# A change to a kernel

A Trainium2 kernel in raw Bass. Each change is traced through the code before it is run; then its result is given, and at the end why.

## The inputs

From the reference program:

~~~python
kernel_name = 'mk_vit_tower_cls_d1_tok_img1024_r4_669928'
~~~

The reference program's inputs, by name, type and shape:

~~~text
x: float32 [32, 256, 256, 1]
cls_tok: float32 [1, 1, 256]
L0_tok_Wa: float32 [1024, 1]
L0_tok_ba: float32 [1]
L0_tok_Wd1: float32 [3072, 3]
L0_tok_bd1: float32 [3]
L0_tok_Wd2: float32 [12288, 3]
L0_tok_bd2: float32 [3]
L0_tok_Wd3: float32 [49152, 3]
L0_tok_bd3: float32 [3]
L0_attn_R: float32 [256, 256]
L0_ffn_gate_w: float32 [8, 256]
L0_ffn_ln_gamma: float32 [256]
L0_ffn_ln_beta: float32 [256]
L0_ffn_fc1s: float32 [8, 1024, 256]
L0_ffn_b1s: float32 [8, 1024]
L0_ffn_fc2s: float32 [8, 256, 1024]
L0_ffn_b2s: float32 [8, 256]
~~~

## The kernel

This version passes the check below. Parts that the changes do not touch are left out, as marked.

~~~python
from contextlib import ExitStack
import concourse.bass as bass
from concourse import mybir
ALU = mybir.AluOpType
ACT = mybir.ActivationFunctionType
AX_X = mybir.AxisListType.X
F32 = mybir.dt.float32
F32R = mybir.dt.float32r
BF16 = mybir.dt.bfloat16
F16 = mybir.dt.float16
I32 = mybir.dt.int32
P = 128
NB = 32
HB = 16
NH = 2
D = 256
NT = 257
NE = 8
NF = 1024
KTOK = NB * NT // NE
NJ = 10
# ... lines 22 to 27 stand in the diff
EPS = 1e-5
MASKED = -1.0e9
PARTS = ((0, 0), (0, 1), (1, 0))
ROUNDS = 12
# ... lines 32 to 34 left out
for _name, _n in [("ident", P), ("same", P), ("before", P), ("causal", P),
                  ("sign", 3), ("slot", 9), ("batch", 1), ("diag", CG), ("pick", NJ), ("fold", P), ("mixed", 4 * CG), ("blocks", P),
                  ("owner", 5), ("rep1", P), ("rep2", P), ("rep3", 2 * P), ("levels", 5 * ROUNDS + 3)]:
# ... lines 38 to 40 left out
def build_program(nc, x, cls_tok, Wa, ba, Wd1, bd1, Wd2, bd2, Wd3, bd3, R, gate_w, gate_wT, gamma, beta,
                  fc1T, b1, fc2T, b2, b2T, const, out, debug=None):
    ctx = ExitStack()
    with ctx:
        def sb(name, shape, dt=F32):
            return ctx.enter_context(nc.sbuf_tensor(name, shape, dt))
        def sem(name):
            return ctx.enter_context(nc.semaphore(name))
        rows = nc.dram_tensor("rows", [NB * NT, DG], F32).ap()
        out_rows = out.rearrange("b t d -> (b t) d")
        bank = [ctx.enter_context(nc.psum_tensor(f"bank{i}", [P, 512], F32)) for i in range(8)]
        Zb, Hb, Tb, Rb, Sb, Pb, Ab0, Ab1 = bank
        Ab = [Ab0, Ab1]
# ... lines 54 to 95 left out
        mm2 = sb("mm2", [P, 2])
# ... lines 97 to 124 left out
        def sb(name, shape, dt=F32):
            return phase.enter_context(nc.sbuf_tensor(name, shape, dt))
# ... lines 127 to 130 left out
        def cut(n):
            a[0] += n
            assert a[0] <= 10816, a[0]
            return ARENA[:, a[0] - n:a[0]]
        WP = cut(NH * D * NJ).rearrange("p (h c j) -> p h c j", h=NH, c=D)
        wp_end = a[0]
        bsum = [{lv: cut((D >> lv) * 3) for lv in (1, 2, 3)} for _ in range(NH)]
        band = {lv: cut(3 * (D >> lv) * 3).rearrange("p (k m) -> p k m", k=3) for lv in (1, 2, 3)}
        bandA = cut(32)
        Xc = [cut(NH * D).rearrange("p (h c) -> p h c", h=NH) for _ in range(2)]
        L1 = cut(NH * 128).rearrange("p (h c) -> p h c", h=NH)
        late, a[0] = a[0], wp_end
        I2 = cut(NH * 64).rearrange("p (h c) -> p h c", h=NH)
        I1 = cut(NH * 128).rearrange("p (h c) -> p h c", h=NH)
        OP = [cut(LEAF * P).rearrange("p (g m) -> p g m", g=LEAF) for _ in range(2)]
        Ex = [cut(NH * DG).rearrange("p (h c) -> p h c", h=NH) for _ in range(2)]
        assert a[0] <= late - 2 * NH * D - NH * 128
# ... lines 148 to 154 stand in the diff
        hc = [sb(f"hc{i}", [P, NH, D]) for i in range(4)]
        gwb = sb("gwb", [P, NE, D])
        clsb = sb("clsb", [P, D])
        ET = [sb(f"ET{i}", [P, 2, NT]) for i in range(2)]
        GT = [sb(f"GT{i}", [P, 2, NE + NT]) for i in range(2)]
        H1 = [sb(f"H1{i}", [P, NH, D]) for i in range(4)]
# ... lines 161 to 171 left out
        TUG = sb("TUG", [P, NB, NH, NE])
        TEG = sb("TEG", [P, NB, NH, NE])
# ... lines 174 to 181 left out
        CX = sb("CX", [P, DG])
        ch = sb("ch", [P, DG])
# ... lines 184 to 189 left out
        WH = [[ctx.enter_context(nc.sbuf_tensor(f"w{l}{'hl'[i]}{eh}", [P, k, n], F32R)) for i in range(2)]
              for l, k, n in ((1, 2, NF), (2, 8, D)) for eh in range(2)]
# ... lines 192 to 194 left out
        raw = ctx.enter_context(nc.sbuf_tensor("raw", [P, 2 * NF], F32))
# ... lines 196 to 198 left out
        ob = [ctx.enter_context(nc.sbuf_tensor(f"ob{i}", [P, D], F32)) for i in range(3)]
        yg = [ctx.enter_context(nc.sbuf_tensor(f"yg{i}", [P, 9, DG], F32)) for i in range(2)]
        names = """ld_const ld_x0 ld_x1 ld_x2 ld_x3 ld_par ld_band0 ld_band1 ld_band2 ld_band3 ld_bias ld_cls cvt wp wp_part wp_v rep lg_mm lg_m lg_r z_mm z_c z_e bw_t bw_c w8_mm w8 wide
# ... lines 202 to 208 stand in the diff
            if not isinstance(count, int) or count > 0:
                eng.wait_ge(s[name], count)
        def apart(eng):
            eng.nop(nofuse=True)
# ... lines 213 to 225 left out
        def spread_blocks(ops, m):
            blocks = OB[:, bass.ds(m.n, 1), :].rearrange("p b (g k) -> p (b g) k", k=CG)
# ... lines 228 to 233 left out
        def steps(eng, emit, ahead=1):
# ... lines 235 to 237 left out
            for k in range(HEAD):
                emit(*images(0, k, True))
            with eng.Fori(HEAD // UNROLL, TAIL // UNROLL) as i:
                for k in range(UNROLL):
                    emit(*images(i, k, False))
            for k in range(TAIL, NB + LAG):
                emit(*images(0, k, True))
        class Job:
            def __init__(self, el, k):
                self.k, self.el, self.eh, self.c = k % 6, el + k // 6, k // 3 % 2, k % 3
                self.q, self.j, self.p = self.el * 2 + self.eh, el * 6 + k, k % 2
                self.e = self.q
                self.half, self.group = (self.q // 4, self.q % 4) if isinstance(self.q, int) else (1, self.q - 4)
                self.q_next = not (isinstance(self.q, int) and self.q == NE - 1)
                self.t0, self.t1 = CHUNKS[self.c]
# ... lines 253 to 260 stand in the diff
        OT_AT, OB_AT = (2, 4, 6), (3, 5, 7)
        TURN_AT, HIGH_AT, LOW_AT, BACK_AT = 3, 4, 5, 6
        WHIGH_AT = (1, 3)
        def flat(weights, half):
            return weights[:, :, :].rearrange("p a b -> p (a b)")[:, half * NF:(half + 1) * NF]
        def second(prev, f):
            cut = CUT[3 if prev.c < 2 else 2]
            return [(n // len(TERMS), n % len(TERMS)) for n in range(cut[f - 1] if f else 0, cut[f])]
        def ring(job, f):
            return (job.k * 8 + f) % 3
        def spread(tiles, at, steps_):
            return [tile for i, tile in enumerate(tiles) if (i + 1) * steps_ // (len(tiles) + 1) == at]
        def back_bank(t):
# ... lines 274 to 282 stand in the diff
                last = isinstance(el, int) and el == 3
                emit(Job(el, k - 1) if k or not isinstance(el, int) or el else None, Job(el, k),
                     Job(el, k + 1) if not last or k < 5 else None,
                     [(Job(el, f), t) for f, t in tiles if not last])
            for k in range(6):
                one(0, k)
            with eng.Fori(1, 3) as el:
                for k in range(6):
                    one(el, k)
            for k in range(6):
                one(3, k)
            emit(Job(3, 5), None, None, [])
        block = ctx.enter_context(nc.Block())
        @block.sync
        def _(sp):
# ... lines 298 to 325 left out
            sp.dma_start(cls_rows[:, D:DG], vcls[0:NB, :]).then_inc(s["cls_st"], 16)
            out_img = out.rearrange("b t d -> b (t d)")
            rows_img = rows.rearrange("(b t) d -> b (t d)", b=NB)
            def emit(_t, _nxt, _a, _b, _c, _d, _e, m):
                if m:
                    dst = out_img[bass.ds(m.n, 1), D:].rearrange("b (h p d) -> p (b h) d", h=NH, p=P)
                    sp.wait_ge(s["base"], m.n + 1)
                    sp.dma_start(dst, Bs[m.p][:, :, :]).then_inc(s[f"base_st{m.p}"], 16)
                    dst = rows_img[bass.ds(m.n, 1), DG:].rearrange("b (h p d) -> p (b h) d", h=NH, p=P)[:, :, 0:D]
                    sp.wait_ge(s["yp"], m.n + 1)
                    sp.dma_start(dst, Yp[m.p][:, :, :]).then_inc(s[f"yp_st{m.p}"], 16)
# ... lines 337 to 351 left out
            sp.wait_ge(s["gt_v"], 2)
            for h in range(NH):
                sp.dma_start(vt[:, :, h, :], GL[:, :, h, :]).then_inc(s["vt_st"], 16)
# ... lines 355 to 364 left out
        def _(po):
# ... lines 366 to 372 left out
            def columns(m):
                after(po, "xc", m.n)
                after(po, "z_done", m.n - 1)
                xv = XS[:, :, :, bass.ds(m.n, 1), :].rearrange("p h g b c -> p h g (b c)")
# ... lines 377 to 379 left out
                g.tensor_tensor(dst[:, :, 128:256].rearrange("p h (g c) -> p h g c", c=CG // 2), x0, x1, ALU.subtract)
                po.wait_ge(s["xc_l"], m.n + 1)
                g.tensor_tensor(dst[:, :, 0:64], L1[:, :, 0::2], L1[:, :, 1::2], ALU.add)
                g.tensor_tensor(dst[:, :, 64:128], L1[:, :, 0::2], L1[:, :, 1::2], ALU.subtract).then_inc(s["xc"], 1)
            def operators(m):
# ... lines 385 to 402 stand in the diff
                if m:
                    po.wait_ge(s["st1"], m.n + 1)
                after(po, "base", t.n - LAG - 1)
                apart(po)
                g.tensor_scalar(A6[:, 0:4], st[:, 1:8:2], EPS, None, ALU.add)
                g.tensor_scalar(nm[t.p][:, :], st[:, 0:8:2], -1.0, None, ALU.mult)
                g.tensor_scalar(A6[:, 4:6], st[:, 5:8:2], 1.0 + EPS, EPS * EPS, ALU.mult, ALU.add)\
                    .then_inc(s["var"], 1)
                po.wait_ge(s["var"], t.n + 1)
                g.tensor_tensor(st[:, 8:14], A6[:, :], mhalf[:, :], ALU.pow).then_inc(s["pow"], 1)
                po.wait_ge(s["pow"], t.n + 1)
                apart(po)
                g.tensor_tensor(N6[t.p][:, 0:4], st[:, 8:12], nm[t.p][:, :], ALU.mult)
                g.tensor_tensor(N6[t.p][:, 4:6], st[:, 12:14], nm[t.p][:, 2:4], ALU.mult)
                g.tensor_scalar(O1[t.p][:, :], st[:, 10:12], 1.0, None, ALU.add).then_inc(s["nrm"], 1)
                g.tensor_copy(TST[:, bass.ds(t.n, 1), :].rearrange("p b k -> p (b k)"), st[:, :]).then_inc(s["tab"], 1)
                if not isinstance(t.n, int) or t.n < NB - 1:
                    if isinstance(t.n, int) and t.n == HEAD - 1:
                        po.wait_ge(s["w8"], 2)
                    operators(t.plus(1))
                if nxt:
                    columns(nxt)
                if isinstance(t.n, int) and t.n == 0:
                    po.wait_ge(s["cls_d"], 2)
                    g.tensor_tensor(cpw[:, 2:4], cpw[:, 0:2], mhalf[:, 0:2], ALU.pow).then_inc(s["cls_p"], 1)
                if isinstance(t.n, int) and t.n == 2:
                    for q in range(2, 4):
                        po.wait_ge(s[f"ld_x{q}"], 16)
# ... lines 431 to 435 left out
            operators(Step(0, 0))
            po.wait_ge(s["st_set"], 2)
            steps(po, emit, 2)
# ... lines 439 to 445 stand in the diff
                for half in range(2):
                    po.wait_ge(s[f"wld{half}"], (layer + 1) * 16)
                    g.tensor_copy(flat((w1s, w2s)[layer][0][0], half), raw[:, half * NF:(half + 1) * NF])\
                        .then_inc(s["whi"], 1)
                    low(0, 0, layer, half)
            tok = bass.IndirectOffsetOnAxis
            def gather(job, t):
                eh, m = job.eh, SLOTS[t]
                po.wait_ge(s["ixd"], job.q * 9 + t + 1)
                apart(po)
# ... lines 456 to 458 left out
            def keep_index(job):
                eh = job.eh
                if not isinstance(job.q, int) or job.q > 1:
                    for r in range(3):
                        po.wait_ge(s[f"scat{r}"], (job.q - 1) * 48)
                apart(po)
                g.tensor_copy(sidx[eh][:, 0:8], idx[eh][:, 0:8])
                g.tensor_copy(sidx[eh][0:SLOTS[8], 8:9], idx[eh][0:SLOTS[8], 8:9]).then_inc(s["idc"], 1)
            def scatter(job, t):
                m = SLOTS[t]
# ... lines 469 to 473 left out
                apart(po)
# ... lines 475 to 481 left out
            po.wait_ge(s["vt_st"], 32)
# ... lines 483 to 485 left out
            def emit(prev, cur, nxt, _tiles):
                split = nxt and cur.q_next and cur.c != 1
                far = Job(cur.el, cur.k + 2) if cur and (cur.q_next or cur.c == 0) else None
                if far and isinstance(far.q, int) and far.q == 0:
                    far = None
                tail = prev and prev.c == 2
                for u in range(3):
                    if prev and not tail:
                        scatter(prev, prev.t0 + u)
                    if far:
                        gather(far, far.t0 + u)
                    if split and u:
                        low(1 - cur.eh, cur.q + 1, cur.c // 2, u - 1)
                for u in range(3):
                    if tail:
                        scatter(prev, prev.t0 + u)
                if cur and cur.c == 1 and cur.q_next:
                    keep_index(Job(cur.el, cur.k + 2))
            jobs(po, emit)
        @block.scalar
        def _(act):
# ... lines 507 to 511 left out
            A = nc.scalar
# ... lines 513 to 518 left out
            def mix_exp(i):
                act.wait_ge(s["z_c"], 3 * i + 3)
                A.activation(z2[:, i, 1:NJ], z2[:, i, 1:NJ], ACT.Exp)
                A.activation(z2[:, i, 0:1], zz[:, i, 0:1], ACT.Exp, scale=-1.0).then_inc(s["z_e"], 1)
# ... lines 523 to 528 left out
            def base_rows(m, h):
                if h == 0:
                    after(act, f"base_st{m.p}", m.h * 16)
                half = A.activation(Bs[m.p][:, h, :], H1[m.r][:, h, :], ACT.Identity,
# ... lines 533 to 535 left out
            def emit(t, _nxt, _a, b, c, d, _e, m):
                if isinstance(t.n, int) and t.n == EARLY + 8:
                    act.wait_ge(s["gt_c"], 6)
                    A.activation(GM[:, 0:EARLY, :, :], GL[:, 0:EARLY, :, :], ACT.Tanh).then_inc(s["gt_t"], 1)
                if isinstance(t.n, int) and t.n == 2:
                    act.wait_ge(s["cls_d"], 3)
                    A.activation(cgl[:, :], cgl[:, :], ACT.Tanh).then_inc(s["cls_a"], 1)
                if isinstance(t.n, int) and t.n == 3:
                    act.wait_ge(s["lg_mm"], 2)
                    mix_exp(1)
                if c:
                    after(act, "sm", c.n - 1)
                    act.wait_ge(s["et"], c.n + 1)
                    A.activation(ET[c.p][:, :, 1:NT], Tb[:, :].rearrange("p (c t) -> p c t", c=2), ACT.Copy)\
# ... lines 550 to 562 stand in the diff
                if d:
                    after(act, "av", d.n - 1)
                    act.wait_ge(s["pt"], d.n + 1)
                    A.activation(PTS[d.p][:, :], Pb[:, 0:384], ACT.Copy).then_inc(s["pt_ev"], 1)
                if old:
                    base_rows(old, 1)
                if c:
                    act.wait_ge(s["er"], c.n + 1)
                    A.activation(GT[c.p][:, :, NE + 1:], Rb[:, :].rearrange("p (c t) -> p c t", c=2), ACT.Copy)\
                        .then_inc(s["er_ev"], 1)
                if b:
                    after(act, "av", b.n - 3)
                    act.wait_ge(s["nrm"], t.n + 1)
                    for h in range(NH):
                        last = A.activation(Ex[b.r][:, h, 0:D], hc[b.r][:, h, :], ACT.Identity,
                                            bias=N6[t.p][:, h:h + 1], scale=ST[t.p][:, 8 + h:9 + h])
                    last.then_inc(s["hcE"], 1)
                if m:
                    after(act, f"yp_st{m.p}", m.h * 16)
                    act.wait_ge(s["nrm"], t.n + 1)
                    for h in range(NH):
                        last = A.activation(Yp[m.p][:, h, :], H1[m.r][:, h, :], ACT.Identity,
# ... lines 585 to 593 left out
            A.activation(levelp, cst("levels"), ACT.Copy).then_inc(s["levels"], 1)
            def high(eh, q, layer, half):
                hi = (w1s, w2s)[layer][eh][0]
                act.wait_ge(s[f"wld{half}"], (q * 2 + layer + 1) * 16)
                A.activation(flat(hi, half), raw[:, half * NF:(half + 1) * NF], ACT.Copy).then_inc(s["whi"], 1)
            def high_rows(job):
                after(act, "hmm", (job.j - 1) * 8)
                for d in range(2):
                    act.wait_ge(s["yr"], job.j * 2 + d + 1)
                    A.activation(yT[job.p][0][:, d, 0:job.w], bank[2 + d][:, 0:job.w], ACT.Copy).then_inc(s["yhi"], 1)
            act.wait_ge(s["gt_c"], 12)
            A.activation(GM[:, EARLY:NB, :, :], GL[:, EARLY:NB, :, :], ACT.Tanh).then_inc(s["gt_t"], 1)
            A.activation(gelu0[:, :], GM[:, 0, 0, 0:1], ACT.Gelu_apprx_tanh)
            act.wait_ge(s["v_set"], 1)
# ... lines 608 to 616 left out
            def hidden(cur, f):
# ... lines 618 to 621 left out
                A.activation(h[:, 0:cur.w], h[:, 0:cur.w], ACT.Gelu_apprx_tanh,
                             bias=b1s[:, bass.ds(cur.e, 1), f]).then_inc(s["hact"], 1)
                act.wait_ge(s["hact"], n)
                A.activation(hT[cur.p][0][:, f, 0:cur.w], h[:, 0:cur.w], ACT.Copy).then_inc(s["hhi"], 1)
            def weighed(prev, t):
# ... lines 627 to 635 left out
                A.activation(ob[t % 3][0:m, :], src, ACT.Copy,
                             scale=yg[prev.eh][0:m, t, bass.ds(prev.e + D, 1)]).then_inc(s["omul"], 1)
            def emit(prev, cur, nxt, _tiles):
                for f in SLICES:
                    if cur:
                        hidden(cur, f)
                    if cur and cur.q_next and cur.c != 1 and f in WHIGH_AT:
                        high(1 - cur.eh, cur.q + 1, cur.c // 2, WHIGH_AT.index(f))
                    if nxt and f == HIGH_AT:
                        high_rows(nxt)
                    if prev and prev.c < 2 and f in OB_AT:
                        weighed(prev, prev.t0 + OB_AT.index(f))
                    if prev and prev.c == 2 and f == BACK_AT:
                        for t in range(prev.t0, prev.t1):
                            weighed(prev, t)
# ... lines 651 to 654 left out
        def _(pe):
# ... lines 656 to 729 left out
            def emit(t, _nxt, a, _b, c, d, _e, _m):
# ... lines 731 to 760 left out
                if d:
                    after(pe, "pt_ev", d.n)
                    pe.wait_ge(s["eg_ev"], d.n + 1)
                    pe.wait_ge(s["pexp"], d.n + 1)
                    for q, c0 in enumerate((1, 130, 258)):
                        last = T.transpose(Pb[:, q * P:(q + 1) * P], Pr[d.p][:, c0:c0 + P], ident)
                    last.then_inc(s["pt"], 1)
                if c:
                    keys(c, 1)
                if early and t.n == 3:
# ... lines 771 to 777 stand in the diff
                    T.matmul(Ab[1][:, 0:DG], PTS[d.p][:, 2 * P:3 * P], Ex[d.r][:, 1, :], start=False, stop=True)\
                        .then_inc(s["av"], 1)
                if c:
                    after(pe, "pexp", c.n)
                    pe.wait_ge(s["er_ev"], c.n + 1)
                    for h, (c0, w) in enumerate(((0, W0), (W0, W1))):
                        for j in range(2):
                            T.matmul(Sb[:, c0:c0 + w], ET[c.p][:, j, 1 + h * P:1 + (h + 1) * P], GT[c.p][:, j, 0:w],
                                     start=(j == 0), stop=False)
                        last = T.matmul(Sb[:, c0 + w - P:c0 + w], identb[:, :], causalb[:, :], start=False, stop=True)
# ... lines 788 to 790 left out
            steps(pe, emit)
            pe.wait_ge(s["vsp_t"], 2)
            for h in range(NH):
                for eh in range(2):
                    q = 2 * h + eh
                    last = T.transpose(bank[0][:, q * P:(q + 1) * P],
                                       GV[:, h, eh, :, :].rearrange("p e b -> p (e b)"), ident)
            last.then_inc(s["vsp"], 1)
            for r in range(ROUNDS):
                for eh in range(2):
                    after(pe, f"pass{eh}", r - 1)
                    total = bank[1 + 2 * eh + r % 2]
# ... lines 803 to 806 left out
                    T.matmul(total[:, 0:2], samen[:, :], cna[eh][:, :], start=False, stop=True).then_inc(s[f"thr{eh}"], 1)
            for eh in range(2):
                pe.wait_ge(s[f"pass{eh}"], ROUNDS - 1)
                total = bank[1 + 2 * eh + ROUNDS % 2]
                T.matmul(total[:, 0:2], cst("same"), kcol[:, 2:4], start=True, stop=False)
                pe.wait_ge(s[f"by_v{eh}"], ROUNDS + 1)
                T.matmul(total[:, 0:2], sameh[:, :], cnd[eh][:, :], start=False, stop=True).then_inc(s[f"thr{eh}"], 1)
            for eh in range(2):
                pe.wait_ge(s[f"pass{eh}"], ROUNDS + 1)
            def asked(half, total):
                pe.wait_ge(s["tk_c"], 2 * half + 1)
                T.matmul(total[:, 0:1], cst("same"), cgt[:, half:half + 1], start=True, stop=True)
                T.matmul(total[:, 1:2], cst("before"), tot[:, half:half + 1], start=True, stop=True).then_inc(s["tk_mm"], 1)
            def begun(half, total):
                pe.wait_ge(s["tk_c"], 2 * half + 2)
                T.matmul(total[:, 2:3], cst("before"), tot[:, half:half + 1], start=True, stop=True).then_inc(s["tk_mm"], 1)
            asked(0, bank[2])
            begun(0, bank[2])
            def place(job, t):
                n, m = job.q * 9 + t, SLOTS[t]
                split = isinstance(job.q, int) and job.q == 0
                if t == 0:
# ... lines 829 to 835 stand in the diff
                         stop=True).then_inc(s["smm"], 1)
            def turn(job):
                after(pe, "yt", job.j * 2)
                pe.wait_ge(s[f"gat{job.eh}{job.c}"], 48 * (job.el + 1))
                for d in range(2):
                    for t in range(job.t0, job.t1):
                        m, at = SLOTS[t], (t - job.t0) * P
                        last = T.transpose(bank[2 + d][:, at:at + m], yg[job.eh][0:m, t, d * P:(d + 1) * P],
                                           ident[0:m, 0:m])
                    last.then_inc(s["yt_t"], 1)
            def first(cur, f):
                after(pe, "hlo", cur.j * 8 + f - 2)
                if f == 2 and isinstance(cur.j, int) and cur.j == 0:
                    pe.wait_ge(s["smc"], 9)
                for n, (d, i, k) in enumerate((d, i, k) for d in range(2) for i, k in PARTS):
                    if f == 0 and n % 3 == 0:
                        pe.wait_ge(s["yt"], cur.j * 2 + d + 1)
                    last = T.matmul(Lb[ring(cur, f)][:, 0:cur.w], w1s[cur.eh][i][:, d, f * P:(f + 1) * P],
                                    yT[cur.p][k][:, d, 0:cur.w], start=(n == 0), stop=(n == 5))
# ... lines 855 to 878 left out
            def tail_back(prev):
                pe.wait_ge(s["oev"], prev.q * 2 + 2)
                for d in range(2):
                    for t in range(prev.t0, prev.t1):
                        m, at = SLOTS[t], (t - prev.t0) * P
                        last = T.transpose(back_bank(t)[0:m, d * P:(d + 1) * P], oT[:, d, at:at + m], ident)
                last.then_inc(s["obk"], 1)
            def emit(prev, cur, nxt, tiles):
                if cur:
                    if cur.c == 0:
                        for half in range(2):
                            pe.wait_ge(s[f"wlo{half}"], cur.q * 2 + 1)
                for f in SLICES:
                    if cur:
                        first(cur, f)
                    if prev:
                        if prev.c == 0 and f == 0:
                            for half in range(2):
                                pe.wait_ge(s[f"wlo{half}"], prev.q * 2 + 2)
                        for u, n in second(prev, f):
                            (token_term if prev.c < 2 else tail_term)(prev, u, n)
                        if prev.c == 2 and f == BACK_AT:
                            tail_back(prev)
                    if nxt and f == TURN_AT:
# ... lines 903 to 913 stand in the diff
                if t == 5:
                    turn(Job(0, 0))
            jobs(pe, emit)
        @block.vector
        def _(dve):
# ... lines 919 to 953 left out
            def link(ins):
                k[0] += 1
                ins.then_inc(s["cls_t2"], 1)
                dve.wait_ge(s["cls_t2"], k[0])
# ... lines 958 to 969 left out
            v.tensor_copy(junk[:, 0:1], CX[:, 0:1]).then_inc(s["cls_t"], 1)
# ... lines 971 to 1008 left out
            def mix_in(i):
# ... lines 1010 to 1014 left out
                v.tensor_tensor(three(z2[:, i, 1:NJ]), three(zz[:, i, 1:NJ]),
                                mx3[:, i, :].unsqueeze(2).to_broadcast([HB, 3, 3]), ALU.subtract).then_inc(s["z_c"], 1)
# ... lines 1017 to 1051 left out
            def gate_terms(b0, b1, n):
# ... lines 1053 to 1055 left out
                v.tensor_tensor(GL[:, im, :, :], TUG[:, im, :, :], wide(col(b0, b1, 14, 16), b0, b1), ALU.mult)\
                    .then_inc(s["gt_c"], 1)
                dve.wait_ge(s["gt_c"], n + 1)
                v.tensor_tensor(sd0[:, im, :], sd0[:, im, :], col(b0, b1, 8, 10, 1, 1), ALU.mult).then_inc(s["gt_c"], 1)
# ... lines 1060 to 1062 left out
                dve.wait_ge(s["gt_c"], n + 2)
                v.tensor_tensor(TEG[:, im, :, :], TEG[:, im, :, :], wide(sd0[:, im, :], b0, b1), ALU.mult)\
                    .then_inc(s["gt_c"], 1)
            def gate_sums(b0, b1, n):
                im = slice(b0, b1)
                dve.wait_ge(s["gt_c"], n + 3)
                v.tensor_tensor(GL[:, im, :, :], GL[:, im, :, :], TEG[:, im, :, :], ALU.add).then_inc(s["gt_c"], 1)
                dve.wait_ge(s["gt_c"], n + 4)
                v.tensor_tensor(GL[:, im, :, :], GL[:, im, :, :], GM[:, im, :, :], ALU.add).then_inc(s["gt_c"], 1)
            def gate_scaled(b0, b1, n):
                im = slice(b0, b1)
                dve.wait_ge(s["gt_c"], n + 5)
                v.tensor_tensor(GL[:, im, :, :], GL[:, im, :, :], wide(col(b0, b1, 10, 12), b0, b1), ALU.mult)\
                    .then_inc(s["gt_c"], 1)
            def gate_values(b0, b1, n):
                dve.wait_ge(s["gt_t"], n)
# ... lines 1079 to 1081 left out
                last.then_inc(s["vsp_t"], 1)
            def emit(t, _nxt, a, _b, c, d, _e, _m):
# ... lines 1084 to 1094 left out
                if isinstance(t.n, int) and t.n == EARLY + 6:
                    dve.wait_ge(s["tug"], EARLY)
                    dve.wait_ge(s["teg"], EARLY)
# ... lines 1098 to 1105 left out
                if a:
# ... lines 1107 to 1111 left out
                    v.tensor_tensor(I1[:, :, 1::2], I2[:, :, :], Z[:, :, 64:128], ALU.subtract).then_inc(s["inv"], 1)
                    dve.wait_ge(s["inv"], a.n + 1)
                    v.tensor_tensor(hc[a.r][:, :, 0::2], I1[:, :, :], Z[:, :, 128:256], ALU.add)
                    v.tensor_tensor(hc[a.r][:, :, 1::2], I1[:, :, :], Z[:, :, 128:256], ALU.subtract).then_inc(s["q"], 1)
# ... lines 1116 to 1121 left out
                    apart(dve)
# ... lines 1123 to 1128 left out
                    v.reciprocal(st[:, 14:16], rsm[d.p][:, :]).then_inc(s["rv"], 1)
                if early and t.n == 3:
                    mix_blocks(1)
# ... lines 1132 to 1140 stand in the diff
                    v.tensor_copy(Ex[c.r][:, :, D:DG],
                                  Sb[:, 0:NH * W0].rearrange("p (h e) -> p h e", h=NH)[:, :, 0:NE])\
                        .then_inc(s["eg_ev"], 1)
                    for h, (k0, k1) in enumerate(KEYS):
                        last = v.tensor_reduce(nmx[c.p][:, h:h + 1], Sb[:, k0:k1], AX_X, ALU.max, negate=True)
                    last.then_inc(s["nmax"], 1)
                if d:
                    after(dve, "base", d.n - 3)
# ... lines 1149 to 1155 stand in the diff
                if d:
                    dve.wait_ge(s["h1"], d.n + 1)
# ... lines 1158 to 1163 stand in the diff
                        last = v.bn_aggr(st[:, 4 + 2 * h:6 + 2 * h], bn1[:, h, :])
                    last.then_inc(s["st1"], 1)
                if early and t.n == 0:
# ... lines 1167 to 1171 left out
            steps(dve, emit)
            dve.wait_ge(s["tab"], NB + LAG)
            dve.wait_ge(s["tug"], NB)
            dve.wait_ge(s["teg"], NB)
# ... lines 1176 to 1179 left out
            for h in range(NH):
                v.tensor_scalar(GL[:, :, h, :], GM[:, :, h, :], 1.0, 0.5, ALU.add, ALU.mult).then_inc(s["gt_v"], 1)
            dve.wait_ge(s["vsp"], 1)
            last = v.tensor_copy(V[:, :, 1:NT].rearrange("p a (h t) -> p a h t", h=NH),
                                 bank[0][:, :].rearrange("p (h a t) -> p a h t", h=NH, a=2))
            last.then_inc(s["v_set"], 1)
            dve.wait_ge(s["v_set"], 1)
# ... lines 1187 to 1228 left out
            dve.wait_ge(s["levels"], 1)
# ... lines 1230 to 1239 left out
            def above(half):
                dve.wait_ge(s[f"tf{half}"], 1)
                v.tensor_scalar(ge[:, half, :], V[:, half, :], Tf[:, half:half + 1], None, ALU.is_gt, ALU.add,
                                accum_out=cgt[:, half:half + 1])
                v.tensor_scalar(eq[:, half, :], V[:, half, :], Tf[:, half:half + 1], None, ALU.is_equal, ALU.add,
                                accum_out=tot[:, half:half + 1]).then_inc(s["tk_c"], 1)
# ... lines 1246 to 1257 stand in the diff
            def ranked(half):
                link(v.tensor_tensor_scan(sc[:, half, :], one[:, :], ge[:, half, :], 0.0, ALU.mult, ALU.add))
                v.tensor_copy(tot[:, half:half + 1], sc[:, half, NT - 1:NT]).then_inc(s["tk_c"], 1)
            def slots(half):
                v.tensor_tensor(TB[:, half, 0:NT], sc[:, half, :], ge[:, half, :], ALU.subtract)
                v.tensor_copy(TB[:, half, NT:NT + 1], cst("batch"))
            def slots_of_images(half, total):
                h, n = slice(half, half + 1), slice(NT + 1, NT + 2)
                dve.wait_ge(s["tk_c"], 2 * half + 2)
                dve.wait_ge(s["tk_mm"], 2 * half + 2)
                v.tensor_tensor(fin[:, h], total[:, 2:3], tot[:, h], ALU.add)
                v.tensor_copy(beg[:, h], total[:, 2:3])
                link(v.tensor_copy(TB[:, half, n], total[:, 2:3]))
                link(v.tensor_copy(mm2[:, h], TB[:, half, n]))
                v.tensor_tensor(TB[:, half, NT + 2:NT + 3], beg[:, h], mm2[:, h], ALU.subtract)
                for e in range(2):
                    last = v.tensor_tensor((begM, finM)[e][:, :, half], (beg, fin)[e][:, h].to_broadcast([P, 5]),
                                           cst("owner"), ALU.mult)
                last.then_inc(s["tc"], 1)
# ... lines 1277 to 1283 stand in the diff
            s["ohu"] = sem("slots_begun")
            s["row"] = sem("row_chain")
            def one_hot(job, c0=0, c1=KTOK, begun="ohu", done="ohd"):
                after(dve, "smm", job.q * 9)
                v.tensor_scalar(ohu[:, c0:c1], iot[:, c0:c1], begM[:, bass.ds(job.group, 1), job.half], None, ALU.is_ge)\
                    .then_inc(s[begun], 1)
                dve.wait_ge(s[begun], job.q + 1)
                v.scalar_tensor_tensor(out=oh[:, c0:c1], in0=iot[:, c0:c1], scalar=finM[:, bass.ds(job.group, 1), job.half],
                                       in1=ohu[:, c0:c1], op0=ALU.is_lt, op1=ALU.mult).then_inc(s[done], 1)
            def place(job, t):
                m, n = SLOTS[t], job.q * 9 + t
                if t == 0:
                    if not isinstance(job.q, int) or job.q > 1:
                        for c in range(3):
                            dve.wait_ge(s[f"gat{job.eh}{c}"], 48 * job.el)
# ... lines 1299 to 1301 left out
                v.tensor_scalar(rk[0:m, t:t + 1], cst("slot")[0:m, t:t + 1], B[0:m, NT + 1:NT + 2], B[0:m, NT + 2:NT + 3],
                                ALU.subtract, ALU.subtract)
# ... lines 1304 to 1306 left out
                v.tensor_scalar(jk[0:m, :], B[0:m, 0:NT], rk[0:m, t:t + 1], None, ALU.is_le, ALU.add,
                                accum_out=pos[0:m, t:t + 1]).then_inc(s["smc"], 1)
                dve.wait_ge(s["smc"], n + 1)
                v.tensor_scalar(idx[job.eh][0:m, t:t + 1], pos[0:m, t:t + 1], rowf[0:m, t:t + 1], None, ALU.add)\
                    .then_inc(s["ixd"], 1)
# ... lines 1312 to 1318 left out
            def low_rows(job):
                for d in range(2):
                    dve.wait_ge(s["yhi"], job.j * 2 + d + 1)
                    v.tensor_tensor(yT[job.p][1][:, d, 0:job.w], bank[2 + d][:, 0:job.w],
                                    yT[job.p][0][:, d, 0:job.w], ALU.subtract).then_inc(s["yt"], 1)
            def low_hidden(cur, f):
                dve.wait_ge(s["hhi"], cur.j * 8 + f + 1)
                v.tensor_tensor(hT[cur.p][1][:, f, 0:cur.w], Lb[ring(cur, f)][:, 0:cur.w],
                                hT[cur.p][0][:, f, 0:cur.w], ALU.subtract).then_inc(s["hlo"], 1)
            def with_bias(prev, t):
                m = SLOTS[t]
                if t == 0:
                    dve.wait_ge(s[f"bld{prev.eh}"], (prev.el + 1) * 16)
                dve.wait_ge(s["om"], prev.q * 6 + t + 1)
                if t < 2:
                    after(dve, "omul", prev.q * 9)
                else:
                    dve.wait_ge(s["omul"], prev.q * 9 + t - 1)
                v.tensor_tensor(ot[t % 2][0:m, :], bank[4 + t % 2][0:m, 0:D], b2b[prev.eh][0:m, :], ALU.add)\
                    .then_inc(s["oadd"], 1)
            def tail_bias(prev, d):
                dve.wait_ge(s["omt"], prev.q * 2 + d + 1)
                if d == 0:
                    after(dve, "obk", prev.q)
                apart(dve)
                v.tensor_scalar(oT[:, d, :], bank[4 + d][:, 0:TAIL_W], b2c[:, bass.ds(prev.e, 1), d], None,
# ... lines 1345 to 1377 stand in the diff
            for t in range(3):
                place(Job(0, 0), t)
            one_hot(Job(0, 0), 3 * P, KTOK, "ohu", "ohd")
# ... lines 1381 to 1385 left out
            jobs(dve, emit)
def constants():
# ... lines 1388 to 1436 left out
    levels = [k * 0.25 ** (r + 1) for r in range(ROUNDS) for k in range(4)] + [0.25 ** (r + 1) for r in range(ROUNDS)]
    put("levels", np.tile(np.array(levels + [0.5 ** 25, 0.5 ** 24, 0.5 ** 25]), (P, 1)))
# ... lines 1439 to 1477 left out
~~~

## The check

Each version is built for the chip and then run in the instruction-level simulator with its race detector on. The run must end, and the outputs must be finite and agree with the reference within bounds. A version can fail by a data race, a semaphore race, a deadlock, NaN or inf, wrong values, a read of memory that it has not written, or a refusal by the build. The simulator fills memory that was never written with NaN and refuses most reads of bytes that still belong to an earlier tile.

## Change 1, to the kernel above

~~~diff
--- before.py
+++ after.py
@@ -22,6 +22,7 @@
 CG = 8
 DG = D + NE
 LEAF = 4
+PIECE = 256
 SLOTS = [P] * 8 + [KTOK - 8 * P]
 CHUNKS = [(0, 3), (3, 6), (6, 9)]
 TAIL_W = sum(SLOTS[6:])
@@ -148,7 +149,6 @@
         a[0] = 0
         Ex += [cut(NH * DG).rearrange("p (h c) -> p h c", h=NH) for _ in range(2)]
         PTS = [cut(384) for _ in range(2)]
-        U = [cut(NH * DG).rearrange("p (h c) -> p h c", h=NH) for _ in range(2)]
         assert a[0] <= wp_end
         a[0] = late
         Pr = [cut(388) for _ in range(2)]
@@ -202,7 +202,7 @@
             cls_d cls_p cls_a cls_t et0 et_cls g_cls cls_st cls_g zero
             xc xc_l z_done i4 inv q st0_b st0 var pow nrm st_set hcE et et_ev er er_ev eg_ev sm nmax pexp pt pt_ev av u h1 rv
             st1_b st1 tug teg base yp tab base_st0 base_st1 yp_st0 yp_st1
-            gt_c gt_t gt_v vt_st vsp_t vsp levels v_set thr0 thr1 tc by_v0 by_v1 by_a0 by_a1 pass0 pass1 next0 next1 try0 try1 tlo0 tlo1 tf0 tf1 tk_c tk_mm oh_begun oh_first
+            gt_c gt_t gt_v vt_st vsp_t vsp levels v_set thr0 thr1 tc by_v0 by_v1 by_a0 by_a1 pass0 pass1 next0 next1 try0 try1 tlo0 tlo1 tf0 tf1 tk_c tk_read tk_mm oh_begun oh_first
             ohd smm smc ixc ixd wld0 wld1 bld0 bld1 whi wlo0 wlo1 hhi hlo yhi yr gat00 gat01 gat02 gat10 gat11 gat12 yt_t yt hmm hact om oadd omul omt oev obk scat0 scat1 scat2 idc""".split()
         s = {n: sem(n) for n in names}
         def after(eng, name, count):
@@ -253,8 +253,8 @@
                 self.w = sum(SLOTS[self.t0:self.t1])
         def place_bank(job, t):
             return bank[6 + t % 2] if isinstance(job.q, int) and job.q == 0 else bank[7]
-        def OTHERS(job):
-            return job and isinstance(job.j, int) and job.j == 3
+        def at_job(job, j):
+            return job and isinstance(job.j, int) and job.j == j
         SLICES = range(NF // P)
         CUT = {3: (11, 22, 32, 42, 52, 62, 72, 72), 2: (10, 20, 30, 40, 48, 48, 48, 48)}
         TERMS = [(f, i, k) for f in SLICES for i, k in PARTS]
@@ -274,9 +274,8 @@
             return bank[4 + t % 2][:, 0:D] if t < 8 else bank[4][:, D:2 * D]
         def jobs(eng, emit):
             def one(el, k):
-                if isinstance(el, int) and el == 0 and k < 3:
-                    both = [(3, t) for t in range(9)] + [(6, t) for t in range(9)]
-                    tiles = both[(0, 7, 12)[k]:(7, 12, 18)[k]]
+                if isinstance(el, int) and el == 0:
+                    tiles = [(3 + k // 2 * 3, t) for t in ((0, 1, 2, 3), (4, 5, 6, 7, 8))[k % 2]]
                 else:
                     far = k // 3 * 3 + 6
                     tiles = [(far, t) for t in range(*((0, 0), (0, 4), (4, 9))[k % 3])]
@@ -385,18 +384,8 @@
                 after(po, "z_done", m.n - 1)
                 apart(po)
                 spread_blocks(g, m).then_inc(s["wide"], 1)
-            def emit(t, nxt, _a, b, _c, d, e, m):
+            def emit(t, nxt, _a, b, _c, _d, _e, m):
                 st = ST[t.p]
-                if d:
-                    po.wait_ge(s["eg_ev"], d.n + 1)
-                    apart(po)
-                    g.tensor_copy(TEG[:, bass.ds(d.n, 1), :, :].rearrange("p b h e -> p (b h) e"), Ex[d.r][:, :, D:DG])\
-                        .then_inc(s["teg"], 1)
-                if e:
-                    po.wait_ge(s["u"], e.n + 1)
-                    apart(po)
-                    g.tensor_copy(TUG[:, bass.ds(e.n, 1), :, :].rearrange("p b h e -> p (b h) e"), U[e.p][:, :, D:DG])\
-                        .then_inc(s["tug"], 1)
                 if b:
                     after(po, "hcE", b.n - 1)
                     po.wait_ge(s["st0"], b.n + 1)
@@ -439,7 +428,9 @@
             def low(eh, q, layer, half):
                 hi, lo = (w1s, w2s)[layer][eh]
                 po.wait_ge(s["whi"], (q * 2 + layer) * 2 + half + 1)
-                rest = g.tensor_tensor(flat(lo, half), raw[:, half * NF:(half + 1) * NF], flat(hi, half), ALU.subtract)
+                for c0 in range(0, NF, PIECE):
+                    rest = g.tensor_tensor(flat(lo, half)[:, c0:c0 + PIECE], raw[:, half * NF + c0:half * NF + c0 + PIECE],
+                                           flat(hi, half)[:, c0:c0 + PIECE], ALU.subtract)
                 rest.then_inc(s[f"wlo{half}"], 1)
             po.wait_ge(s["gt_v"], 2)
             for layer in range(2):
@@ -550,13 +541,17 @@
                         .then_inc(s["et_ev"], 1)
                 if d:
                     after(act, "pt", d.n - 1)
-                    after(act, "u", d.n - 1)
+                    after(act, "tug", d.n - 1)
                     after(act, "rv", d.n - 1)
                     act.wait_ge(s["nmax"], d.n + 1)
                     A.activation(Pr[d.p][:, 0:129], Sb[:, KEYS[0][0]:KEYS[0][1]], ACT.Exp, bias=nmx[d.p][:, 0:1],
                                  accum_out=rsm[d.p][:, 0:1])
                     A.activation(Pr[d.p][:, 129:386], Sb[:, KEYS[1][0]:KEYS[1][1]], ACT.Exp, bias=nmx[d.p][:, 1:2],
                                  accum_out=rsm[d.p][:, 1:2]).then_inc(s["pexp"], 1)
+                    act.wait_ge(s["eg_ev"], d.n + 1)
+                    apart(act)
+                    A.activation(TEG[:, bass.ds(d.n, 1), :, :].rearrange("p b h e -> p (b h) e"), Ex[d.r][:, :, D:DG],
+                                 ACT.Copy).then_inc(s["teg"], 1)
                 old = t.back(LAG + 1) if not isinstance(t.n, int) or t.n > LAG else None
                 if old:
                     base_rows(old, 0)
@@ -771,7 +766,8 @@
                     mix_spread(1)
                     pe.wait_ge(s["lg_m"], 2)
                 if d:
-                    after(pe, "u", d.n)
+                    after(pe, "h1", d.n)
+                    after(pe, "tug", d.n)
                     pe.wait_ge(s["pt_ev"], d.n + 1)
                     T.matmul(Ab[0][:, 0:DG], PTS[d.p][:, 0:P], Ex[d.r][:, 0, :], start=True, stop=True)
                     T.matmul(Ab[1][:, 0:DG], PTS[d.p][:, P:2 * P], Ex[d.r][:, 0, :], start=True, stop=False)
@@ -829,7 +825,9 @@
                     pe.wait_ge(s["oh_first" if split else "ohd"], job.q + 1)
                 if t == 3 and split:
                     pe.wait_ge(s["ohd"], 1)
-                if t == 0 and isinstance(job.q, int) and job.q == 3:
+                if t == 4 and isinstance(job.q, int) and job.q == 2:
+                    pe.wait_ge(s["tk_read"], 2)
+                if t == 4 and isinstance(job.q, int) and job.q == 3:
                     pe.wait_ge(s["tc"], 2)
                 after(pe, "smc", n - 1 if isinstance(job.q, int) and job.q == 0 else n)
                 T.matmul(place_bank(job, t)[0:m, 0:NT + 3], oh[:, t * P:t * P + m], TB[:, job.half, :], start=True,
@@ -903,11 +901,12 @@
                         turn(nxt)
                     for tile in spread(tiles, f, 8):
                         place(*tile)
-                    if OTHERS(cur):
-                        if f == 1:
-                            asked(1, bank[7])
-                        if f == 5:
-                            begun(1, bank[7])
+                    if at_job(cur, 3) and f == 0:
+                        pe.wait_ge(s["smc"], 2 * 9 + 4)
+                        asked(1, bank[7])
+                    if at_job(cur, 5) and f == 0:
+                        pe.wait_ge(s["smc"], 3 * 9 + 4)
+                        begun(1, bank[7])
             pe.wait_ge(s["tc"], 1)
             for t in range(9):
                 place(Job(0, 0), t)
@@ -1132,9 +1131,9 @@
                 if d:
                     dve.wait_ge(s["av"], d.n + 1)
                     for h in range(NH):
-                        last = v.scalar_tensor_tensor(out=U[d.p][:, h, :], in0=CX[:, :],
+                        last = v.scalar_tensor_tensor(out=Ab[h][:, 0:D], in0=CX[:, 0:D],
                                                       scalar=Pr[d.p][:, 129 * h:129 * h + 1],
-                                                      in1=Ab[h][:, 0:DG], op0=ALU.mult, op1=ALU.add)
+                                                      in1=Ab[h][:, 0:D], op0=ALU.mult, op1=ALU.add)
                     last.then_inc(s["u"], 1)
                 if c:
                     dve.wait_ge(s["sm"], c.n + 1)
@@ -1149,7 +1148,7 @@
                     dve.wait_ge(s["u"], d.n + 1)
                     dve.wait_ge(s["rv"], d.n + 1)
                     for h in range(NH):
-                        last = v.scalar_tensor_tensor(out=H1[d.r][:, h, :], in0=U[d.p][:, h, 0:D],
+                        last = v.scalar_tensor_tensor(out=H1[d.r][:, h, :], in0=Ab[h][:, 0:D],
                                                       scalar=st[:, 14 + h:15 + h], in1=hc[d.r][:, h, :],
                                                       op0=ALU.mult, op1=ALU.add)
                     last.then_inc(s["h1"], 1)
@@ -1158,6 +1157,12 @@
                     for h in range(NH):
                         last = v.bn_stats(bn1[:, h, :], H1[d.r][:, h, :])
                     last.then_inc(s["st1_b"], 1)
+                    apart(dve)
+                    for h in range(NH):
+                        last = v.scalar_tensor_tensor(out=TUG[:, bass.ds(d.n, 1), h, :].rearrange("p b e -> p (b e)"),
+                                                      in0=CX[:, D:DG], scalar=Pr[d.p][:, 129 * h:129 * h + 1],
+                                                      in1=Ab[h][:, D:DG], op0=ALU.mult, op1=ALU.add)
+                    last.then_inc(s["tug"], 1)
                     dve.wait_ge(s["st1_b"], d.n + 1)
                     apart(dve)
                     for h in range(NH):
@@ -1246,12 +1251,15 @@
             def ranked_at(half):
                 dve.wait_ge(s["tk_c"], 2 * half + 1)
                 link(v.tensor_tensor_scan(sc[:, half, :], one[:, :], eq[:, half, :], 0.0, ALU.mult, ALU.add))
-            def taken(half, total):
+            def asked_for(half, total):
                 h = slice(half, half + 1)
                 dve.wait_ge(s["tk_mm"], 2 * half + 1)
                 v.tensor_scalar(need[:, h], total[:, 0:1], -1.0, float(KTOK), ALU.mult, ALU.add)
-                link(v.tensor_copy(mm2[:, h], total[:, 1:2]))
+                v.tensor_copy(mm2[:, h], total[:, 1:2]).then_inc(s["tk_read"], 1)
+                dve.wait_ge(s["tk_read"], half + 1)
                 link(v.tensor_tensor(need[:, h], need[:, h], mm2[:, h], ALU.subtract))
+            def taken(half):
+                h = slice(half, half + 1)
                 link(v.scalar_tensor_tensor(out=eq[:, half, :], in0=sc[:, half, :], scalar=need[:, h],
                                             in1=eq[:, half, :], op0=ALU.is_le, op1=ALU.mult))
                 link(v.tensor_tensor(ge[:, half, :], ge[:, half, :], eq[:, half, :], ALU.add))
@@ -1277,7 +1285,8 @@
                 dve.wait_ge(s["tc"], half + 1)
             above(0)
             ranked_at(0)
-            taken(0, bank[2])
+            asked_for(0, bank[2])
+            taken(0)
             ranked(0)
             slots(0)
             slots_of_images(0, bank[2])
@@ -1345,33 +1354,32 @@
                                 ALU.add).then_inc(s["oev"], 1)
             def emit(prev, cur, nxt, tiles):
                 for f in SLICES:
+                    if prev and prev.c == 2 and f in OT_AT[0:2]:
+                        tail_bias(prev, OT_AT.index(f))
                     if cur:
                         low_hidden(cur, f)
-                    if prev and f in OT_AT:
-                        u = OT_AT.index(f)
-                        if prev.c < 2:
-                            with_bias(prev, prev.t0 + u)
-                        elif u < 2:
-                            tail_bias(prev, u)
+                    if prev and prev.c < 2 and f in OT_AT:
+                        with_bias(prev, prev.t0 + OT_AT.index(f))
                     if nxt and f == TURN_AT:
                         scaled(nxt)
                     if nxt and f == LOW_AT:
                         low_rows(nxt)
+                    if at_job(cur, 2) and f == 0:
+                        above(1)
+                    if at_job(cur, 2) and f == 2:
+                        ranked_at(1)
+                    if at_job(cur, 3) and f == 1:
+                        asked_for(1, bank[7])
+                    if at_job(cur, 3) and f == 3:
+                        taken(1)
+                    if at_job(cur, 4) and f == 2:
+                        ranked(1)
+                    if at_job(cur, 4) and f == 5:
+                        slots(1)
+                    if at_job(cur, 5) and f == 1:
+                        slots_of_images(1, bank[7])
                     for tile in spread(tiles, f, 8):
                         place(*tile)
-                    if OTHERS(cur):
-                        if f == 0:
-                            above(1)
-                        if f == 1:
-                            ranked_at(1)
-                        if f == 2:
-                            taken(1, bank[7])
-                        if f == 4:
-                            ranked(1)
-                        if f == 6:
-                            slots(1)
-                        if f == 7:
-                            slots_of_images(1, bank[7])
             dve.wait_ge(s["ld_par"], 112)
             dve.wait_ge(s["zero"], 2)
             one_hot(Job(0, 0), 0, 3 * P, "oh_begun", "oh_first")
~~~

### Trace

1. Hunks in order.
- `PIECE = 256` is added.
- Arena `U` is removed.
- Semaphore `tk_read` is added.
- `OTHERS` becomes `at_job`.
- `jobs` gets a new tile schedule for el=0.
- Pool's `TEG`/`TUG` copies are dropped.
- `low` runs in four pieces.
- ACT writes `TEG` and waits on `tug` instead of `u`.
- PE's `av` waits on `h1` and `tug`.
- PE `place` gets waits on `tk_read` and `tc` at t=4, and `asked`/`begun` move to jobs 3 and 5.
- DVE writes u in place in `Ab`, reads it for `H1`, and writes `TUG`.
- `taken` is split in two, and the half-1 work spreads over jobs 2 to 5. `tail_bias` now comes before `low_hidden`.

2. `low`: c0 = 0, 256, 512, 768 covers NF=1024. Only the last piece increments `wlo`. Each Q7 core finishes its own share of one instruction before the next, and the instruction completes when all cores are done, so the last increment covers all four. Closed.

3. In-place u: out and in1 are `Ab[h][:, 0:D]`, fp32 in PSUM, and in0 is `CX` in SBUF. That is one PSUM tensor input and a 4-byte write, both of which the Trainium skill's PSUM page allows. `H1` waits `u >= d.n+1`, reads `Ab` and takes `hc` from SBUF. `TUG` reads columns D:DG, which u leaves alone. Can PE overwrite early? PE waits `h1 >= d.n` and `tug >= d.n`, so image d.n-1 is read out of both banks before `av` writes them. For d.n=0 neither of these two waits applies and there is no earlier image to read; d.n=1 needs 1 and 1; d.n=31 needs 31 and 31. Closed, and the bank conflict closes with it.

4. `Pr[d.p]` has two buffers. ACT waits `tug >= d.n-1`, so the `TUG` read of image d.n-2 is over; `pt` covers the transposes. `TUG` shapes: out [P,8], in0 [P,8], in1 [P,8]. DVE's own wait on `tug` at EARLY+6 formerly needed Pool to follow `u`. The write now sits in the same DVE step as u, so the count arrives no later in the program.

5. `TEG` on ACT: `eg_ev >= d.n+1` precedes the read of `Ex[d.r][:, :, D:DG]`, shapes [P,2,8]. The next writer of that ring slot is DVE, which waits on `sm(c.n)`. PE issues that after `pexp >= c.n`, an ACT instruction behind the old `TEG` copies in ACT's strict FIFO. No cycle: ACT already waited `nmax`, which DVE increments after `eg_ev`.

6. Half-1 threshold work. After half 0, `tk_c`=2, `tk_mm`=2, `tk_read`=1. Job 2 f=0: `above(1)` makes `tk_c`=3. Job 3 f=0: PE waits `smc >= 22`, so tiles 0 to 3 of q=2 are read from bank 7, then `asked` makes `tk_mm`=3. DVE at f=1 reads both columns before `place(6,4)`, and `tk_read`=2. PE's `place` of q=2, t=4 waits for 2. Job 4 f=5: `ranked(1)` came at f=2, so `tk_c`=4. Job 5 f=0: `smc >= 31`, `begun` makes `tk_mm`=4, and DVE at f=1 increments `tc` to 2, for which PE's q=3, t=4 waits. Closed.

7. `tail_bias` before `low_hidden`: for c=2, CUT is 10, 20, 30, 40, 48, so d=0 (24 terms) ends at f=2 and d=1 at f=4. PE's `first(cur, f)` needs only `hlo` up to index f-3. No cycle.

8. New schedule, el=0. k=0: q=1 tiles 0-3; k=1: q=1 tiles 4-8; k=2, 3: q=2; k=4, 5: q=3. Gathers run at cur.k for job k+2. cur=1 gathers job 3, tiles 0-2, needing `ixd` 10 to 12, placed at k=0. cur=2 needs tiles 3-5 and cur=3 needs 6-8, each placed by k=1. cur=4 needs q=2 tiles 0-2, placed at k=2. Each gather has its own `ixd` wait, so these close.

9. The other reader of `idx` is `keep_index`. At cur.c == 1, el=0, k=1, Pool calls `keep_index(Job(0, 3))`, q=1, eh=1. Its body waits on `scat` only when q > 1, then does `apart(po)`, copies `idx[1][:, 0:8]` and `idx[1][0:SLOTS[8], 8:9]`. There is no `ixd >= 18` wait, and a nop is not a wait on DVE. What orders tile 8's write before this copy?

10. Pool in that job first runs `scatter(Job 0, t)` for t=0..2 and gathers of job 3, whose largest `ixd` wait is 9+2+1 = 12. The scatter needs `ob` weighed by ACT, which follows `oadd` from DVE's `with_bias(prev, 2)` at f=6 (OT_AT[2]). So the most DVE progress Pool can inherit there is `with_bias` at f=6. The scatter's and `weighed`'s own wait lines are left out.

11. Before the change, k=1 held `both[7:12]`: five tiles at `(i+1)*8//6` = 1, 2, 4, 5, 6. The q=1 tiles 7 and 8 went at f=1 and f=2, ahead of `with_bias` at f=4 and f=6, so `oadd` covered them. Now k=1 holds q=1 tiles 4, 5, 6, 7, 8 at f=1, 2, 4, 5, 6. Tile 8 is placed at f=6, and in `emit` the loop over `spread(tiles, f, 8)` stands after `with_bias`. The chain through `oadd`, `omul` and the scatter therefore carries tiles 4 to 7, not tile 8.

12. Does another chain help? ACT's weighing at f=7 follows `hidden(cur, 7)`, which needs PE's `first(cur, 7)`, issued after PE's `place` of tile 8. That place waits `smc >= 17`, tile 7, and `first(cur, 7)` waits `hlo` for f=4 only. This orders the matmul of tile 8, but not DVE's later `tensor_scalar(idx[1][0:m, 8:9], ...)` raising `ixd` to 18. Pool's copy of column 8 and DVE's write of it stay unordered.

13. Other calls: cur.k=4 keeps q=2, placed by k=3; el=1, k=1 keeps q=3, placed at k=4, 5 of el=0. Those precede by a whole job. Only the first call is exposed.

14. Weighing: PSUM reuse, bank 7 sharing and the counts close. The lost ordering on `idx[1][:, 8:9]` between DVE and Pool does not, on any printed line. The forecast is a data race.

Verdict before the run: it fails with a data race (chance of passing: 17 in 100).

### Result

The version failed with a data race.

~~~text
RaceCondition: Single-core race (core 0)
READ(idx1) without proper synchronization with prior op WRITE(idx1) which is DVE instruction #1126, but this READ is only synchronized with DVE instructions through #1122.
Prior Instruction I-9327 : DVE TensorScalarPtr wait:S[smc]>=18 out=[dt.int32@idx1_set+8:[[9, 4], [1, 1]]] in=[dt.float32@pos_set+8:[[9, 4], [1, 1]], dt.float32@rowf_set+8:[[9, 4], [1, 1]]] op0=AluOpType.add reverse0=False op1=AluOpType.bypass reverse1=False apply_transpose=False is_tensor_scalar_addr=False is_scalar_tensor_tensor=False is_tensor_tensor_scan=False negate_second_output=False  update:S[ixd]++1
Current Instruction I-1035 :  PL TensorCopy out=[dt.int32@sidx1_set+8:[[9, 4], [1, 1]]] in=[dt.int32@idx1_set+8:[[9, 4], [1, 1]]]  update:S[idc]++1
~~~

## Trying a fix

Steps 9 to 12 found it: the Pool copy I-1035 of `idx1` column 8 is ordered after DVE #1122, while tile 8's write is #1126 (I-9327). `keep_index` needs its own wait for all nine `ixd` counts of `job.q`; placed there, it serves every call.

~~~diff
--- before.py
+++ after.py
@@ -449,4 +449,5 @@
                     .then_inc(s[f"gat{eh}{t // 3}"], 16)
             def keep_index(job):
+                po.wait_ge(s["ixd"], job.q * 9 + 9)
                 eh = job.eh
                 if not isinstance(job.q, int) or job.q > 1:
~~~

For q=1 the wait is `ixd >= 18`, raised by the very write that raced, so both copies follow all nine tiles. The risk is a deadlock: DVE reaches tile 8 at f=6 of job 1, and what that needs from Pool precedes `keep_index`. The last count is 72 for q=7, which eight times nine tiles reach. A later fault, hidden by this stop, remains possible in jobs 2 to 5. Chance of passing: 84 in 100.

The patched version passed the check.

The run confirms that the wait cures the race and that its counts can be reached; the patched version was not run on a chip. All of change 1 stays. Pool gives up running past job 1 before tile 8's index is written. For the calls of step 13 the wait likely adds no new order. Another place, not run, is the tile list in `jobs`, with tile 8 back ahead of `with_bias`; the copy would then rest on the output chain again.

## Why change 1 failed

The rule is the Trainium skill's big-picture page: engines run in parallel and meet only through semaphores. Before the change, q=1 tiles 7 and 8 stood at f=1 and f=2 of job 1, so the output chain likely carried Pool past them. A chip would be exposed too: Pool could copy column 8 before tile 8's index is written, which likely steers a scatter (not run).

The trace in hindsight. The forecast was right. Steps 9 to 12 decided it: no `ixd` wait in `keep_index`, tile 8 at f=6 behind `with_bias`, and no other printed chain. The slots 1, 2, 4, 5, 6 hold on a recount, and in the message `[9, 4]` is a row step of 9 over 4 partitions, which match KTOK 1028 minus 1024. Step 10 rests in part on left-out wait lines of `scatter` and `weighed`; the message, which shows Pool ordered short of tile 8's write, settles that doubt. The in-place PSUM and half-1 steps find support in the patched version, which passed and differs from the failing one only by the added wait; that settles nothing about a chip. The later calls in step 13 get no such support, since the added wait covers them too.

To carry over. When work is moved to later slots of a software pipeline, list every reader of its result on other engines and check that each is still ordered after the write, by its own wait or by a chain of waits that reaches past the new slot; here the gathers waited on `ixd`, while the copy in `keep_index` had no such wait and likely relied on the output chain, which passed the old slot but not the new one.
